# A change to a kernel

A Trainium2 kernel in raw Bass. Each change is traced through the code before it is run; then its result is given, and at the end why.

## The inputs

The reference program's inputs, by name, type and shape:

~~~text
x: float32 [1354, 256]
adj: float32 [1354, 1354]
L0_gnn_Wq: float32 [256, 256]
L0_gnn_bq: float32 [256]
L0_gnn_Wk: float32 [256, 256]
L0_gnn_bk: float32 [256]
L0_gnn_Wv: float32 [256, 256]
L0_gnn_bv: float32 [256]
L1_gnn_W_sa: float32 [256, 256]
L1_gnn_a_sa: float32 [1, 512]
L1_gnn_W_gcnb: float32 [256, 256]
L1_gnn_b_gcnb: float32 [256]
L1_gnn_Wa: float32 [1, 512]
L1_gnn_ba: float32 [1]
L1_gnn_Wb: float32 [1, 512]
L1_gnn_bb: float32 [1]
L2_gnn_W: float32 [256, 256]
L2_gnn_b: float32 [256]
L3_gnn_W: float32 [256, 256]
L3_gnn_U: float32 [256, 256]
~~~

## The kernel

This version passes the check below. Parts that the changes do not touch are left out, as marked.

~~~python
from contextlib import ExitStack
import concourse.bass as bass
from concourse import mybir
ALU = mybir.AluOpType
ACT = mybir.ActivationFunctionType
F32 = mybir.dt.float32
F32R = mybir.dt.float32r
AX_X = mybir.AxisListType.X
P = 128
N = 1354
D = 256
C = D // P
NB = -(-N // P)
# ... lines 14 to 16 left out
WA = D + 4
BANK = 512
SCORE_CHUNKS = [(0, 452), (452, 452), (904, N - 904)]
PAIRS = (NB + 1) // 2
XB = 3
PER_BANK = 4
P_CHUNKS = [(b * BANK, min((b + 1) * BANK, N)) for b in range(XB)]
# ... lines 24 to 29 stand in the diff
HALF_SCALE = 0.5 * D ** -0.5
def graph_layers_kernel(nc, x, adj, adjT, wq, wk, wvT, wsa, wgcn, w2, w3, w3T, u3T, asa, cols, rows, eye, out):
    with ExitStack() as ctx:
        def sb(name, shape, dt=F32):
            return ctx.enter_context(nc.sbuf_tensor(name, shape, dt))
        def ps(name, shape):
            return ctx.enter_context(nc.psum_tensor(name, shape, F32))
        def sem(name):
            return ctx.enter_context(nc.semaphore(name))
# ... lines 39 to 46 left out
        v_hi = sb("v_hi", [P, NB, W], F32R)
        v_lo = sb("v_lo", [P, NB, W], F32R)
        wa_hi = sb("wa_hi", [P, C, WA], F32R)
# ... lines 50 to 63 stand in the diff
        wlr = sb("wlr", [P, C, 2])
        bqk = sb("bqk", [P, C])
        bqc = sb("bqc", [P, 1])
        bq_rep = sb("bq_rep", [P, C, P])
        ident = sb("ident", [P, P])
# ... lines 69 to 82 left out
        vb_buf = sb("vb_buf", [P, 2, D])
        stats = sb("stats", [P, 6])
        mv = sb("mv", [P, 2])
        veps = sb("veps", [P, 1])
# ... lines 87 to 93 stand in the diff
        r_all = sb("r_all", [P, NB])
        mx3 = sb("mx3", [P, 4])
        mx = sb("mx", [P, 1])
# ... lines 97 to 111 left out
        slb = a_buf[0]
        s_pair = [s_buf, a_buf[1]]
        def h_block(i, layer):
# ... lines 115 to 122 stand in the diff
                      for h in (h_hi, h_lo)]
        wq_sb, wk_sb, w3T_sb, u3T_sb, gq, uw = [
            adjT_sb[:, n // 2, (n % 2) * C * D:(n % 2 + 1) * C * D].rearrange("p (c n) -> p c n", c=C)
            for n in range(6)]
        bv_row, b2_row, bg_row, bab = rows_sb[:, 0:D], rows_sb[:, D:2 * D], rows_sb[:, 2 * D:3 * D], rows_sb[:, 3 * D:]
        bq_col, bk_col = cols_sb[:, 0, :], cols_sb[:, 1, :]
        ps_s = ps("ps_s", [P, 3, BANK])
        ps_x = ps("ps_x", [P, XB, BANK])
        ps_o = ps("ps_o", [P, BANK])
        ps_t = ps("ps_t", [P, BANK])
        ps_pair = [ps_o, ps_t]
# ... lines 134 to 140 stand in the diff
        adj_in = [sem("adj_in0"), sem("adj_in1")]
        out_sent = sem("out_sent")
        passed = sem("passed")
        consts_set, pads_set, ident_in = sem("consts_set"), sem("pads_set"), sem("ident_in")
        prep_mm, prep_cp, prep_v = sem("prep_mm"), sem("prep_cp"), sem("prep_v")
        cols_in, wv_in, uw_set, gram_set = sem("cols_in"), sem("wv_in"), sem("uw_set"), sem("gram_set")
        w_hi_set, w_lo_set = sem("w_hi_set"), sem("w_lo_set")
        stats_done, mv_done, veps_set, ln_done = sem("stats_done"), sem("mv_done"), sem("veps_set"), sem("ln_done")
        z_done, zt_done, hhi_done, hlo_done = sem("z_done"), sem("zt_done"), sem("hhi_done"), sem("hlo_done")
        proj_done, biased = sem("proj_done"), sem("biased")
        vhi_done, vlo_done = sem("vhi_done"), sem("vlo_done")
        t_done, thi_done, tlo_done = sem("t_done"), sem("thi_done"), sem("tlo_done")
        scored, added, maxed, shifted, nb_done = (sem("scored"), sem("added"), sem("maxed"), sem("shifted"),
                                                  sem("nb_done"))
        exp_done, p_done, p_end_done, pt_done = sem("exp_done"), sem("p_done"), sem("p_end_done"), sem("pt_done")
        phi_done, plo_done, agg_done = sem("phi_done"), sem("plo_done"), sem("agg_done")
# ... lines 157 to 162 stand in the diff
                                                         sem("exp1_done"))
        nonzero_done, deg_mm = sem("nonzero_done"), sem("deg_mm")
        phi1_done, plo1_done, ahi_done, alo_done = sem("phi1_done"), sem("plo1_done"), sem("ahi_done"), sem("alo_done")
        xa_done, xb_done, t1_done = sem("xa_done"), sem("xb_done"), sem("t1_done")
        zz_done, t2_done, ez_done = sem("zz_done"), sem("t2_done"), sem("ez_done")
        al_set, ral_done, sal_done, z1_done, th_done, half_done, counted = (
            sem(n) for n in ("al_set", "ral_done", "sal_done", "z1_done", "th_done", "half_done", "counted"))
        x1_added, deg_done, mask2_done, agg2_done, x2_added = (sem("x1_added"), sem("deg_done"), sem("mask2_done"),
                                                               sem("agg2_done"), sem("x2_added"))
        from_one = [agg_done, proj_done, x1_added, agg2_done, ln_done, mv_done, th_done, vlo_done, x_added, hlo_done,
# ... lines 173 to 177 left out
        def wait(eng, s, value):
            if not (isinstance(value, int) and value <= 0):
                eng.wait_ge(s, value + 1 if any(s is t for t in from_one) else value)
# ... lines 181 to 190 left out
        def _(sp):
            def weight(dst, src, signal):
                sp.dma_start(dst, src.rearrange("(c p) n -> p c n", p=P)).then_inc(signal, 16)
            def x_part(part):
                b0, b1 = X_PARTS[part]
                sp.dma_start(x_sb[:, b0:b1, :],
                             x[b0 * P:b1 * P, :].rearrange("(b p) d -> p b d", p=P)).then_inc(x_in[part], 16)
            sp.dma_start(cols_sb[:, :, :], cols).then_inc(cols_in, 16)
# ... lines 199 to 203 left out
            sp.dma_start(ident[:, :], eye).then_inc(ident_in, 16)
            x_part(2)
            sp.wait_ge(pads_set, 1)
            sp.dma_start(x_sb[0:LAST, NB - 1, :], x[(NB - 1) * P:N, :]).then_inc(x_in[-1], 16)
            weight(w3T_sb[:, :, :], w3T, lw_in)
            weight(u3T_sb[:, :, :], u3T, lw_in)
            sp.dma_start(rows_sb[:, :], rows.partition_broadcast(P)).then_inc(v_in, 16)
            sp.dma_start(asa_sb[:, :, :], asa.partition_broadcast(P)).then_inc(v_in, 16)
            def adj_rows(i, u, half, a):
                base = 6 * a if u == 0 else 5 * a
                if a == 0:
                    if not isinstance(i, int) or i >= 2:
                        wait_apart(sp, added, 3 * i - 3)
                        wait_apart(sp, nonzero_done, i - 1)
                elif not isinstance(i, int) or i >= 2:
                    wait(sp, p_done, (XB - 1) * (i - 1))
                    wait_apart(sp, p_end_done, i - 1)
                sp.dma_start(a_buf[u][:, 0:N], adj[bass.ds(i * P, P), :]).then_inc(adj_in[u], 16)
            def adj_last(a):
                if a == 0:
                    wait(sp, added, 3 * (NB - 2))
                    wait(sp, nonzero_done, NB - 2)
                else:
                    wait(sp, p_done, (XB - 1) * (NB - 2))
                    wait(sp, p_end_done, NB - 2)
                sp.dma_start(a_buf[0][0:LAST, 0:N], adj[(NB - 1) * P:N, :]).then_inc(adj_in[0], 16)
            adj_rows(0, 0, 0, 0)
            adj_rows(1, 1, 0, 0)
            weight(wsa_sb[:, :, 0:D], wsa, v_in)
            weight(wg_sb[:, :, 0:D], wgcn, v_in)
            with sp.Fori(1, (NB - 1) // 2, 1) as k:
                for u in range(2):
                    adj_rows(2 * k + u, u, k, 0)
            adj_last(0)
            sp.wait_ge(prep_mm, 5)
            sp.wait_ge(w_lo_set, 2)
# ... lines 240 to 246 stand in the diff
            adj_rows(1, 1, 0, 1)
            with sp.Fori(1, (NB - 1) // 2, 1) as k:
                for u in range(2):
                    adj_rows(2 * k + u, u, k, 1)
            adj_last(1)
            def send(i):
                wait(sp, x_added, NB + i + 1)
                sp.dma_start(out[bass.ds(i * P, P), :], x_sb[:, i, :]).then_inc(out_sent, 16)
            with sp.Fori(0, NB - 1, 1) as i:
                send(i)
            wait(sp, x_added, 2 * NB)
            sp.dma_start(out[(NB - 1) * P:N, :], x_sb[0:LAST, NB - 1, :]).then_inc(out_sent, 16)
            sp.wait_ge(out_sent, 16 * NB)
        @block.gpsimd
        def _(pool):
# ... lines 262 to 266 left out
            def ln(i, base):
                wait_apart(pool, mv_done, base + i + 1)
                pool.tensor_scalar(veps[:, :], mv[:, 1:2], EPS, None, ALU.add).then_inc(veps_set, 1)
                pool.tensor_scalar(negmean[:, :], mv[:, 0:1], -1.0, None, ALU.mult)
# ... lines 271 to 273 left out
                pool.tensor_tensor(mr_all[:, i, 0:1], negmean[:, :], mr_all[:, i, 1:2], ALU.mult).then_inc(ln_done, 1)
            start_counts(pool, ln_done, x1_added)
            for part, (b0, b1) in enumerate(X_PARTS):
                b1 = NB if part == len(X_PARTS) - 1 else b1
                wait(pool, mv_done, b1)
                pool.tensor_scalar(mr_all[:, b0:b1, 1], mr_all[:, b0:b1, 1], EPS, None, ALU.add)
                pool.tensor_scalar(mr_all[:, b0:b1, 0], mr_all[:, b0:b1, 0], -1.0, None,
                                   ALU.mult).then_inc(veps_set, 1)
                pool.wait_ge(veps_set, part + 1)
                pool.tensor_tensor(mr_all[:, b0:b1, 1], mr_all[:, b0:b1, 1], mhalf[:, 0:1].broadcast_to((P, b1 - b0)),
                                   ALU.pow).then_inc(rstd_set, 1)
                pool.wait_ge(rstd_set, part + 1)
                pool.tensor_tensor(mr_all[:, b0:b1, 0], mr_all[:, b0:b1, 0], mr_all[:, b0:b1, 1],
                                   ALU.mult).then_inc(ln_done, b1 - b0)
            def count(i, rows):
                wait(pool, counted, i + 1)
                wait(pool, nonzero_done, i + 1)
                pool.tensor_tensor(cnt[0:rows, 0:N], f(cnt[0:rows, 0:N]), f(m_tmp[0:rows, 0:N]),
                                   ALU.add).then_inc(counted, 1)
# ... lines 293 to 296 left out
            pool.tensor_tensor(x_sb[:, :, :], x_sb[:, :, :], bv_row.unsqueeze(1).broadcast_to((P, NB, D)),
                               ALU.add).then_inc(bv_added, 1)
# ... lines 299 to 304 left out
                ln(i, NB)
            def sums(i, u, j0=0, j1=NB):
                if not isinstance(i, int) or i >= 2:
# ... lines 308 to 314 stand in the diff
                pool.tensor_tensor(at_lo[:, :], adjT_sb[:, i, :], f(at_hi[:, :]), ALU.subtract).then_inc(alo_done, 1)
            def add_half(i):
# ... lines 317 to 322 stand in the diff
            sums(0, 0, EARLY, NB).then_inc(sums_done, 1)
            sums(1, 1).then_inc(sums_done, 1)
            adj_lo(1)
            sums(2, 0).then_inc(sums_done, 1)
            def step1(i, u):
                inside = not isinstance(i, int)
                if inside or i + 3 < NB:
                    sums(i + 3, 1 - u).then_inc(sums_done, 1)
                if inside or i + 2 < NB:
                    adj_lo(i + 2)
# ... lines 333 to 338 stand in the diff
                step1(2 * k + 2, 0)
            for i in range(NB - 4, NB):
                step1(i, i % 2)
# ... lines 342 to 344 left out
            def plus_eye(i, u, half_i):
                wait(pool, adj_in[u], 16 * (half_i + 1 + (6 if u == 0 else 5)))
                pool.tensor_tensor(a_buf[u][:, bass.ds(i * P, P)], a_buf[u][:, bass.ds(i * P, P)], ident[:, :],
                                   ALU.add).then_inc(eye_added, 1)
            def times_s(i, u):
                for b, (at, end) in enumerate(P_CHUNKS[:-1]):
                    wait(pool, exp_done, XB * (NB + i) + b + 1)
                    pool.tensor_tensor(p_buf[:, at:end], p_buf[:, at:end], a_buf[u][:, at:end],
                                       ALU.mult).then_inc(p_done, 1)
# ... lines 354 to 361 left out
            pool.tensor_tensor(a_buf[0][:, (NB - 1) * P:N], a_buf[0][:, (NB - 1) * P:N], ident[:, 0:LAST],
                               ALU.add).then_inc(eye_added, 1)
# ... lines 364 to 366 left out
        def _(act):
            start_counts(act, th_done, t1_done)
            def split_w(dst, src):
                act.activation(dst, src, ACT.Copy).then_inc(w_hi_set, 1)
            def h_hi_part(i, layer):
# ... lines 372 to 374 left out
                act.activation(h_block(i, layer)[0], ps_x[:, i % 2, 0:D].rearrange("p (c n) -> p c n", c=C),
                               ACT.Relu).then_inc(hhi_done, 1)
            def z(i, layer):
                wait(act, ln_done, layer * NB + i + 1)
                if i >= 2:
                    wait(act, zt_done, layer * NB + i - 1)
# ... lines 381 to 394 stand in the diff
                h_hi_part(0, layer)
                z(2, layer)
                h_hi_part(1, layer)
                z(3, layer)
            def project_all(layer, others={}):
                for i in range(NB + 1):
                    if i in others:
                        others[i]()
                    if i + 2 < NB:
                        h_hi_part(i + 2, layer)
                    if i >= 1:
                        values(i - 1, layer)
                    if i + 4 < NB:
                        z(i + 4, layer)
            def t_hi_part(pair, n, a):
                wait(act, t_done, a * PAIRS + pair + 1)
                for c in range(C):
                    src = ps_t[:, c * D:c * D + n]
                    if a == 0:
                        ins = act.activation(t_hi[:, c, 0:n], src, ACT.Identity, bias=bqk[:, c:c + 1])
                    else:
                        ins = act.activation(t_hi[:, c, 0:n], src, ACT.Copy)
                ins.then_inc(thi_done, 1)
            def exp(i, u, a):
                wait(act, nb_done, a * NB + i + 1)
                wait(act, pt_done, XB * (a * NB + i))
                for b, (at, end) in enumerate(P_CHUNKS):
                    act.activation(p_buf[:, at:end], s_buf[:, at:end], ACT.Exp, bias=nb[:, 0:1],
                                   scale=1.0 if a else 2.0, accum_out=rowsum3[:, u, b:b + 1]).then_inc(exp_done, 1)
            def p_hi_part(i, a):
                for b in range(XB):
                    n = min(PER_BANK, NB - PER_BANK * b) * P
# ... lines 427 to 430 left out
                    act.activation(pt_hi[:, b * BANK:b * BANK + n], ps_x[:, b, 0:n], ACT.Copy).then_inc(phi_done, 1)
# ... lines 432 to 457 left out
            split_w(wb_hi[:, :, :], wv_sb[:, :, :])
            z(3, 0)
            def split_gq():
                act.wait_ge(prep_cp, 4)
                split_w(wa_hi[:, :, 0:D], gq)
            project_all(0, {2: split_gq, T_STEP + 1: lambda: t_hi_part(0, 2 * P, 0)})
            act.wait_ge(prep_mm, 4)
            act.activation(uw, ps_o[:, :].rearrange("p (c n) -> p c n", c=C), ACT.Copy).then_inc(uw_set, 1)
            def weights1():
                act.wait_ge(prep_v, 6)
                wait(act, proj_done, NB)
# ... lines 469 to 475 stand in the diff
                act.wait_ge(prep_mm, 5)
                act.activation(gram[:, :, :], ps_o[:, :].rearrange("p (c n) -> p c n", c=C),
                               ACT.Copy).then_inc(gram_set, 1)
            attention(0, set_gram, weights1)
            def adj_hi(i):
                wait(act, ahi_used, i)
                wait(act, alo_done, i)
                act.activation(at_hi[:, :], adjT_sb[:, i, :], ACT.Copy).then_inc(ahi_done, 1)
# ... lines 484 to 491 stand in the diff
                wait(act, plo1_done, i)
                act.activation(pt_hi[:, :], s_pair[u][:, :], ACT.Exp, scale=-1.0 / TINY).then_inc(phi1_done, 1)
                act.activation(p_buf[:, :], s_pair[u][:, :], ACT.Exp, scale=-1.0 / TINY).then_inc(exp1_done, 1)
            def gate_exp(i):
                wait(act, zz_done, 2 * i + 2)
                wait(act, al_set, 2 * i)
                act.activation(ez[:, :], zzb[:, :], ACT.Exp, scale=-1.0).then_inc(ez_done, 1)
            def t1(i, u):
                wait(act, sal_done, i + 1)
                wait(act, z1_done, i)
                act.activation(t1_buf[:, :], ps_xa[u][:, 0:D], ACT.Copy, scale=sal[:, 0:1]).then_inc(t1_done, 1)
            def tanh(i, u):
                wait(act, z1_done, i + 1)
                wait(act, x1_added, i)
                act.activation(th_buf[:, :], t2_buf[:, u, :], ACT.Tanh, scale=0.5).then_inc(th_done, 1)
                wait(act, th_done, i + 1)
# ... lines 508 to 513 stand in the diff
                gate_exp(i)
                if inside or i + 1 < NB:
                    exp1(i + 1, 1 - u)
                t1(i, u)
# ... lines 518 to 529 left out
            split_w(wa_hi[:, :, 0:D], w2_sb[:, :, :])
            first_h(2)
            gate_exp(NB - 1)
            project_all(2, {1: lambda: t1(NB - 1, 0), 2: lambda: tanh(NB - 1, 0)})
# ... lines 534 to 536 left out
            split_w(wa_hi[:, :, 0:D], gram[:, :, :])
            split_w(wb_hi[:, :, 0:D], w3_sb[:, :, :])
# ... lines 539 to 541 left out
            project_all(3, {T_STEP + 1: lambda: t_hi_part(0, 2 * P, 1)})
            attention(1)
        @block.vector
        def _(dve):
            def split_w(dst, src, hi, n):
                dve.wait_ge(w_hi_set, n)
                dve.tensor_tensor(dst, src, f(hi), ALU.subtract).then_inc(w_lo_set, 1)
# ... lines 549 to 554 left out
            def h_lo_part(i, layer):
                wait(dve, hhi_done, layer * NB + i + 1)
                hi, lo = h_block(i, layer)
                dve.scalar_tensor_tensor(out=lo, in0=ps_x[:, i % 2, 0:D].rearrange("p (c n) -> p c n", c=C),
                                         scalar=0.0, in1=f(hi), op0=ALU.max, op1=ALU.subtract).then_inc(hlo_done, 1)
            def bias(i):
# ... lines 561 to 576 stand in the diff
                    wait(dve, vhi_done, (4 * NB if layer else 0) + i + 1)
                    if layer == 0:
                        dve.tensor_scalar(r_all[:, i:i + 1], bank[:, D:D + 1], bqc[:, 0:1], None, ALU.add)
                    dve.tensor_tensor(v_lo[:, i, 0:D], bank[:, 0:D], f(v_hi[:, i, 0:D]),
                                      ALU.subtract).then_inc(vlo_done, 1)
                else:
                    wait(dve, vhi_done, 3 * NB + i + 1)
                    dve.tensor_tensor(v_lo[:, i, 0:D], vb_buf[:, u, :], f(v_hi[:, i, 0:D]),
                                      ALU.subtract).then_inc(vlo_done, 1)
# ... lines 586 to 588 left out
            def project_all(layer, others={}):
                for i in range(NB + 1):
                    if i in others:
                        others[i]()
                    if i + 2 < NB:
                        h_lo_part(i + 2, layer)
                    if i < NB and layer == 2:
                        bias(i)
                    if i >= 1:
                        v_lo_part(i - 1, layer)
            def t_lo_part(pair, n, a):
                wait(dve, thi_done, a * PAIRS + pair + 1)
                for c in range(C):
                    src = ps_t[:, c * D:c * D + n]
                    if a == 0:
                        ins = dve.scalar_tensor_tensor(out=t_lo[:, c, 0:n], in0=src, scalar=bqk[:, c:c + 1],
                                                       in1=f(t_hi[:, c, 0:n]), op0=ALU.add, op1=ALU.subtract)
                    else:
                        ins = dve.tensor_tensor(t_lo[:, c, 0:n], src, f(t_hi[:, c, 0:n]), ALU.subtract)
                ins.then_inc(tlo_done, 1)
            def mask_rows(i, u, half_i, a):
# ... lines 610 to 614 left out
                else:
                    wait(dve, eye_added, i + 1)
                    dve.tensor_scalar(m_buf[u][:, 0:N], a_buf[u][:, 0:N], 0.0, -BIG, ALU.is_le,
                                      ALU.mult).then_inc(mask3_done, 1)
            def add_adj(i, u, half_i, a):
# ... lines 620 to 625 left out
                for n, (at, size) in enumerate(SCORE_CHUNKS):
                    wait_apart(dve, scored, 3 * (a * NB + i) + n + 1)
                    dve.tensor_tensor_reduce(s_buf[:, at:at + size], ps_s[:, n, 0:size],
                                             extra[:, at:at + size] if a == 0 else f(extra[:, at:at + size]),
                                             1.0, -3.4e38, ALU.add, ALU.max, mx3[:, n:n + 1]).then_inc(added, 1)
# ... lines 631 to 633 left out
                if a == 0:
                    r = r_all[:, bass.ds(i, 1)]
                    dve.tensor_scalar(mr[:, :], mx[:, :], r, None, ALU.add).then_inc(shifted, 1)
                    wait(dve, shifted, i + 1)
                    dve.tensor_scalar(nb[:, :], mr[:, :], r, -2.0, ALU.subtract, ALU.mult).then_inc(nb_done, 1)
                else:
                    dve.tensor_scalar(nb[:, :], mx[:, :], -1.0, None, ALU.mult).then_inc(nb_done, 1)
            def times_s(i, u, a):
                if a:
# ... lines 643 to 645 left out
                    dve.tensor_tensor(p_buf[:, at:end], p_buf[:, at:end], a_buf[u][:, at:end],
                                      ALU.mult).then_inc(p_end_done, 1)
            def p_lo_part(i, a):
                for b in range(XB):
                    n = min(PER_BANK, NB - PER_BANK * b) * P
                    wait(dve, phi_done, XB * (a * NB + i) + b + 1)
                    dve.tensor_tensor(pt_lo[:, b * BANK:b * BANK + n], ps_x[:, b, 0:n],
                                      f(pt_hi[:, b * BANK:b * BANK + n]), ALU.subtract).then_inc(plo_done, 1)
            def add_out(i, u, a):
                wait(dve, exp_done, XB * (a * NB + i) + XB)
                wait(dve, rinv_done, a * NB + i)
                dve.tensor_reduce(rowsum[:, :], rowsum3[:, u, :], AX_X, ALU.add).then_inc(summed, 1)
# ... lines 658 to 662 left out
                dve.scalar_tensor_tensor(out=x_sb[:, i, :], in0=ps_o[:, 0:D], scalar=rinv[:, 0:1], in1=x_sb[:, i, :],
                                         op0=ALU.mult, op1=ALU.add).then_inc(x_added, 1)
# ... lines 665 to 711 left out
            dve.memset(halves[:, :], 0.5)
            dve.wait_ge(cols_in, 16)
            for c in range(C):
# ... lines 715 to 723 stand in the diff
                final = part == len(X_PARTS) - 1
                b1 = NB if final else b1
                dve.wait_ge(x_in[part], 32 if final else 16)
# ... lines 727 to 733 left out
            dve.tensor_scalar(wv_sb[:, :, D:D + 1], ps_x[:, 2, 0:C].unsqueeze(2), HALF_SCALE, None,
                              ALU.mult).then_inc(prep_cp, 1)
            first_h(0)
            dve.wait_ge(prep_mm, 2)
            dve.tensor_scalar(bqk[:, :], ps_x[:, 2, C:2 * C], HALF_SCALE, None, ALU.mult).then_inc(prep_cp, 1)
            dve.tensor_scalar(bqc[:, :], ps_x[:, 2, 2 * C:2 * C + 1], HALF_SCALE, None, ALU.mult).then_inc(prep_cp, 1)
            x_part_stats(1)
            split_w(wb_lo[:, :, :], wv_sb[:, :, :], wb_hi[:, :, :], 1)
            x_part_stats(2)
            def set_gq():
                dve.wait_ge(prep_mm, 3)
                dve.tensor_scalar(gq, ps_o[:, :].rearrange("p (c n) -> p c n", c=C), HALF_SCALE, None,
                                  ALU.mult).then_inc(prep_cp, 1)
            project_all(0, {1: set_gq, 4: lambda: split_w(wa_lo[:, :, 0:D], gq, wa_hi[:, :, 0:D], 2),
                            T_STEP + 1: lambda: t_lo_part(0, 2 * P, 0)})
            def weights1():
                dve.wait_ge(v_in, 64)
                for c in range(C):
# ... lines 752 to 767 stand in the diff
                if j1 < NB:
                    dve.wait_ge(early_sums, 1)
                else:
                    wait(dve, sums_done, i + 1)
                return dve.scalar_tensor_tensor(out=s_pair[u][:, at], in0=adjT_sb[:, i, at], scalar=0.0,
                                                in1=s_pair[u][:, at], op0=ALU.is_equal, op1=ALU.add)
# ... lines 774 to 776 left out
            project_all(1, {NB: masked_early})
            def leaky(i, u):
                wait(dve, masked_done, i + 1)
                dve.scalar_tensor_tensor(out=s_pair[u][:, :], in0=s_pair[u][:, :], scalar=0.01, in1=s_pair[u][:, :],
                                         op0=ALU.mult, op1=ALU.max).then_inc(leaky_done, 1)
# ... lines 782 to 785 left out
            def gates_in(i, u):
# ... lines 787 to 789 left out
                dve.tensor_tensor(zz[:, :], ps_xb[u][:, D:W], ext_all[:, i, :], ALU.add).then_inc(zz_done, 1)
                dve.tensor_tensor(t2_buf[:, u, :], ps_xb[u][:, 0:D], bg_row, ALU.add).then_inc(t2_done, 1)
                wait(dve, zz_done, 2 * i + 1)
                dve.tensor_scalar(zzb[:, :], zz[:, :], -87.0, None, ALU.max).then_inc(zz_done, 1)
            def gate(i, u):
# ... lines 795 to 797 left out
                dve.tensor_scalar(al[:, 0:2], ez[:, :], 1.0, None, ALU.add).then_inc(al_set, 1)
                dve.tensor_scalar(al[:, 2:3], ps_xa[u][:, D:D + 1], EPS, None, ALU.add).then_inc(al_set, 1)
# ... lines 800 to 804 left out
                dve.tensor_tensor(sal[:, :], ral[:, 0:1], ral[:, 2:3], ALU.mult).then_inc(sal_done, 1)
            def join(i, u):
                wait(dve, t1_done, i + 1)
                wait(dve, t2_done, i + 1)
                dve.scalar_tensor_tensor(out=t2_buf[:, u, :], in0=t2_buf[:, u, :], scalar=ral[:, 1:2], in1=t1_buf[:, :],
                                         op0=ALU.mult, op1=ALU.add).then_inc(z1_done, 1)
            def stats1(i):
                wait_apart(dve, x1_added, i + 1)
                ln_stats(i, 2 * NB)
# ... lines 814 to 819 left out
            def step1(i, u):
# ... lines 821 to 826 left out
                if inside or i >= 1:
                    stats1(i - 1)
                if inside or i + 1 < NB:
                    p1_lo(i + 1)
                join(i, u)
            step1(0, 0)
            with dve.Fori(0, (NB - 3) // 2, 1) as k:
# ... lines 834 to 852 stand in the diff
                dve.tensor_scalar(m_buf[u][:, :], adjT_sb[:, i, :], 0.0, None, ALU.not_equal).then_inc(mask2_done, 1)
            def out2(i, u):
                wait(dve, agg2_done, i + 1)
                dve.scalar_tensor_tensor(out=x_sb[:, i, :], in0=ps_pair[u][:, 0:D], scalar=rdeg[:, bass.ds(i, 1)],
                                         in1=x_sb[:, i, :], op0=ALU.mult, op1=ALU.add).then_inc(x2_added, 1)
                wait_apart(dve, x2_added, i + 1)
                ln_stats(i, 3 * NB)
            dve.wait_ge(deg_done, 2)
# ... lines 861 to 868 stand in the diff
                    out2(2 * k + u, u)
            mask2(NB - 1, 0)
            out2(NB - 3, 0)
# ... lines 872 to 874 left out
            project_all(3, {T_STEP + 1: lambda: t_lo_part(0, 2 * P, 1)})
            attention(1)
        @block.tensor
        def _(pe):
            start_counts(pe, agg_done, proj_done, agg2_done, hi_used, hi1_used, ahi_used)
            def weight_product(out_ap, lhsT, rhs):
                for m in range(C):
                    for c in range(C):
                        ins = pe.matmul(out_ap[:, m * D:(m + 1) * D], lhsT[:, c, m * P:(m + 1) * P], rhs[:, c, :],
                                        start=(c == 0), stop=(c == C - 1))
                ins.then_inc(prep_mm, 1)
            def transpose_z(i, layer):
# ... lines 887 to 890 left out
                for c in range(C):
                    ins = pe.transpose(ps_x[:, u, c * P:(c + 1) * P], z_buf[:, u, c * P:(c + 1) * P], ident[:, :])
                ins.then_inc(zt_done, 1)
            def weight_column(col, w, b):
                for m in range(C):
                    for c in range(C):
                        ins = pe.matmul(ps_x[:, 2, col + m:col + m + 1], w[:, c, m * P:(m + 1) * P], b[:, c:c + 1],
                                        start=(c == 0), stop=(c == C - 1))
                return ins
            pe.wait_ge(w_in, 32)
            pe.wait_ge(prep_v, 1)
# ... lines 902 to 907 left out
            for c in range(C):
                ins = pe.matmul(ps_x[:, 2, 2 * C:2 * C + 1], bq_rep[:, c, :], bk_col[:, c:c + 1],
                                start=(c == 0), stop=(c == C - 1))
# ... lines 911 to 923 stand in the diff
                    return ins
                if layer == 0:
# ... lines 926 to 940 stand in the diff
                else:
                    ins = product(bank[:, 0:D], h, [(w[0][:, 0:D], w[1][:, 0:D]) for w in wb])
                ins.then_inc(proj_done, 1)
            def project_all(layer, weights, others={}):
                pe.wait_ge(w_lo_set, weights)
                for i in range(NB):
                    if i + 2 < NB:
                        transpose_z(i + 2, layer)
                    project(i, layer)
                    if i in others:
                        others[i]()
            def make_t(pair, at, n, a):
                wait(pe, tlo_done, a * PAIRS + pair)
                for m in range(C):
                    for c in range(C):
                        ins = products(pe, ps_t[:, m * D:m * D + n],
                                       (wa_hi[:, c, m * P:(m + 1) * P], wa_lo[:, c, m * P:(m + 1) * P]),
                                       (hT[0][:, c, bass.ds(at, n)], hT[1][:, c, bass.ds(at, n)]), c == 0, c == C - 1)
                ins.then_inc(t_done, 1)
            def score(i, u, pair, a, first=False):
                wait(pe, tlo_done, a * PAIRS + pair + 1)
                mine = slice(u * P, (u + 1) * P)
                for n, (at, size) in enumerate(SCORE_CHUNKS):
                    if first and n == 1:
                        wait(pe, vlo_done, 5 * NB if a else NB)
                    wait(pe, added, 3 * (a * NB + i - 1) + n + 1)
                    for c in range(C):
                        ins = products(pe, ps_s[:, n, 0:size], (t_hi[:, c, mine], t_lo[:, c, mine]),
                                       (hT[0][:, c, at:at + size], hT[1][:, c, at:at + size]), c == 0, c == C - 1)
                    ins.then_inc(scored, 1)
            def transpose_p(i, a):
                for b in range(XB):
# ... lines 973 to 979 left out
                    n = min(PER_BANK, NB - PER_BANK * b)
                    for t in range(n):
                        j = PER_BANK * b + t
                        ins = pe.transpose(ps_x[:, b, t * P:(t + 1) * P], p_buf[:, j * P:(j + 1) * P], ident[:, :])
                    ins.then_inc(pt_done, 1)
            def weighted(out_ap, p, v, wait_lo, hi_sem):
                for j in range(NB):
                    at = slice(j * P, (j + 1) * P)
                    pe.matmul(out_ap, p[0][:, at], v[0](j), start=(j == 0), stop=False)
                    ins = pe.matmul(out_ap, p[0][:, at], v[1](j), start=False, stop=False)
                ins.then_inc(hi_sem, 1)
                wait_lo()
                for j in range(NB):
                    ins = pe.matmul(out_ap, p[1][:, j * P:(j + 1) * P], v[0](j), start=False, stop=(j == NB - 1))
                return ins
# ... lines 995 to 1003 left out
            def attention(a, after_first=None, before_last_lo=None):
                wait(pe, vlo_done, (5 * NB if a else NB) - 1)
# ... lines 1006 to 1024 left out
                aggregate(NB - 3, a)
                transpose_p(NB - 2, a)
                score(NB - 1, 0, PAIRS - 1, a)
                aggregate(NB - 2, a)
# ... lines 1029 to 1035 stand in the diff
            pe.wait_ge(prep_cp, 4)
            weight_product(ps_o, u3T_sb, w3T_sb)
            def layer3_weights():
                pe.wait_ge(uw_set, 1)
                weight_product(ps_o, w3T_sb, uw)
            def first_z(layer):
# ... lines 1042 to 1048 stand in the diff
                if later:
                    wait(pe, t2_done, i - 1)
                    wait(pe, zz_done, 2 * i - 2)
                weighted(ps_xb[u][:, 0:W], (at_hi, at_lo), (lambda j: g[0][:, j, :], lambda j: g[1][:, j, :]),
                         lambda: wait(pe, alo_done, i + 1), ahi_used).then_inc(xb_done, 1)
                if between:
                    between()
                wait(pe, phi1_done, i + 1)
                if later:
# ... lines 1058 to 1071 stand in the diff
                    aggregate1(2 * k + u, u)
            first_z(2)
# ... lines 1074 to 1080 stand in the diff
                    wait(pe, x2_added, i - 1)
                for j in range(NB):
                    for part in (v_hi, v_lo):
                        ins = pe.matmul(ps_pair[u][:, 0:D], m_buf[u][:, j * P:(j + 1) * P], part[:, j, 0:D],
                                        start=(j == 0 and part is v_hi), stop=(j == NB - 1 and part is v_lo))
                ins.then_inc(agg2_done, 1)
            wait(pe, vlo_done, 4 * NB)
            aggregate2(0, 0)
            aggregate2(1, 1)
            with pe.Fori(1, NB // 2, 1) as k:
                for u in range(2):
# ... lines 1092 to 1098 stand in the diff
    import numpy as _np
    import concourse.bacc as _bacc
    from concourse import mybir as _mybir
# ... lines 1102 to 1127 left out
~~~

## The check

Each version is built for the chip and then run in the instruction-level simulator with its race detector on. The run must end, and the outputs must be finite and agree with the reference within bounds. A version can fail by a data race, a semaphore race, a deadlock, NaN or inf, wrong values, a read of memory that it has not written, or a refusal by the build. The simulator fills memory that was never written with NaN and refuses most reads of bytes that still belong to an earlier tile.

## Change 1, to the kernel above

~~~diff
--- before.py
+++ after.py
@@ -24,6 +24,7 @@
 X_PARTS = [(0, 3), (3, 7), (7, NB - 1)]
 EPS = 1e-5
 BIG = 3.0e38
+LEFT_STEP = 6
 EARLY = NB - 3
 T_STEP = 5
 TINY = 2.0 ** -60
@@ -50,14 +51,11 @@
         wa_lo = sb("wa_lo", [P, C, WA], F32R)
         wb_hi = sb("wb_hi", [P, C, W], F32R)
         wb_lo = sb("wb_lo", [P, C, W], F32R)
-        wl_hi = sb("wl_hi", [P, C, P], F32R)
-        wl_lo = sb("wl_lo", [P, C, P], F32R)
         wv_sb = sb("wv_sb", [P, C, W])
         wsa_sb = sb("wsa_sb", [P, C, WA])
         wg_sb = sb("wg_sb", [P, C, W])
         gram = sb("gram", [P, C, D])
         x_stats = sb("x_stats", [P, NB, 6])
-        wl_sb = sb("wl_sb", [P, C, P])
         asa_sb = sb("asa_sb", [P, 2, D])
         rows_sb = sb("rows_sb", [P, 3 * D + 2])
         cols_sb = sb("cols_sb", [P, 6, C])
@@ -87,7 +85,7 @@
         mhalf = sb("mhalf", [P, 1])
         negmean = sb("negmean", [P, 1])
         mr_all = sb("mr_all", [P, NB, 2])
-        right_all = sb("right_all", [P, NB])
+        sides = sb("sides", [P, 2, NB])
         ext_all = sb("ext_all", [P, NB, 2])
         ones = sb("ones", [P, 1])
         halves = sb("halves", [P, 1])
@@ -115,8 +113,8 @@
             if layer in (0, 3):
                 return [t[:, :, i * P:(i + 1) * P] for t in hT]
             return [t[:, i % 3, :, :] for t in (h_hi, h_lo)]
-        def v_bank(i, layer):
-            return ps_s[:, i % 2 if layer == 1 else i % 3, :]
+        def v_bank(i):
+            return ps_s[:, i % 3, :]
         m_tmp, cnt = m_buf
         w2_sb, w3_sb = wv_sb[:, :, 0:D], wg_sb[:, :, 0:D]
         t_hi, t_lo = [h[:, 0:2, :, :].rearrange("p a c n -> p (a c n)").rearrange("p (c n) -> p c n", c=C)
@@ -134,7 +132,7 @@
         ps_g = [ps_t, ps_o]
         ps_xa = [ps_o[:, :], ps_s[:, 0, :]]
         ps_xb = [ps_t[:, :], ps_s[:, 1, :]]
-        ps_left = [ps_s[:, 2, :], ps_x[:, 2, :]]
+        LEFT_BANKS = [ps_x[:, 2, :], ps_x[:, 1, :], ps_s[:, 2, :]]
         x_in = [sem(f"x_in{part}") for part in range(len(X_PARTS))]
         w_in, v_in, lw_in, adjT_in = (sem(n) for n in ("w_in", "v_in", "lw_in", "adjT_in"))
         w2_in, w3_in = sem("w2_in"), sem("w3_in")
@@ -157,6 +155,7 @@
         hi_used, hi1_used, ahi_used = sem("hi_used"), sem("hi1_used"), sem("ahi_used")
         rinv_done, x_added = sem("rinv_done"), sem("x_added")
         rstd_set, early_sums = sem("rstd_set"), sem("early_sums")
+        left_done, slb_set = sem("left_done"), sem("slb_set")
         bv_added, summed = sem("bv_added"), sem("summed")
         eye_added, mask3_done = sem("eye_added"), sem("mask3_done")
         sums_done, masked_done, leaky_done, exp1_done = (sem("sums_done"), sem("masked_done"), sem("leaky_done"),
@@ -240,7 +239,7 @@
             sp.dma_start(adjT_sb[:, :, :], adjT.rearrange("b p n -> p b n")).then_inc(adjT_in, 16)
             sp.wait_ge(w_lo_set, 2)
             sp.dma_start(w2_sb, w2.rearrange("(c p) n -> p c n", p=P)).then_inc(w2_in, 16)
-            sp.wait_ge(w_lo_set, 5)
+            sp.wait_ge(w_lo_set, 4)
             sp.dma_start(w3_sb, w3.rearrange("(c p) n -> p c n", p=P)).then_inc(w3_in, 16)
             sp.wait_ge(exp1_done, NB)
             adj_rows(0, 0, 0, 1)
@@ -308,7 +307,7 @@
                     wait(pool, exp1_done, i - 1)
                 return pool.tensor_tensor(tiles(s_pair[u][:, :])[:, j0:j1, :],
                                           slb[:, bass.ds(i * P, P)].unsqueeze(1).broadcast_to((P, j1 - j0, P)),
-                                          right_all[:, j0:j1].unsqueeze(2).broadcast_to((P, j1 - j0, P)), ALU.add)
+                                          sides[:, 0, j0:j1].unsqueeze(2).broadcast_to((P, j1 - j0, P)), ALU.add)
             def adj_lo(i):
                 wait(pool, xb_done, i)
                 wait(pool, ahi_done, i + 1)
@@ -317,6 +316,7 @@
                 wait(pool, half_done, i + 1)
                 pool.tensor_tensor(x_sb[:, i, :], x_sb[:, i, :], th_buf[:, :], ALU.add).then_inc(x1_added, 1)
             adj_lo(0)
+            wait(pool, slb_set, 1)
             wait(pool, vlo_done, NB + 2 * EARLY)
             sums(0, 0, 0, EARLY).then_inc(early_sums, 1)
             wait(pool, vlo_done, 3 * NB)
@@ -333,6 +333,7 @@
                 if inside or i >= 1:
                     ln(i - 1, 2 * NB)
                 add_half(i)
+            wait(pool, slb_set, len(LEFT_BANKS))
             step1(0, 0)
             with pool.Fori(0, (NB - 5) // 2, 1) as k:
                 step1(2 * k + 1, 1)
@@ -381,14 +382,13 @@
                 act.activation(z_buf[:, i % 2, :], x_sb[:, i, :], ACT.Identity, bias=mr_all[:, i, 0:1],
                                scale=mr_all[:, i, 1:2]).then_inc(z_done, 1)
             def values(i, layer):
-                u, bank = i % 2, v_bank(i, layer)
+                u, bank = i % 2, v_bank(i)
                 if layer == 2:
                     wait(act, biased, i + 1)
                     act.activation(v_hi[:, i, 0:D], vb_buf[:, u, :], ACT.Copy).then_inc(vhi_done, 1)
                 else:
                     wait(act, proj_done, layer * NB + i + 1)
                     if layer == 1:
-                        act.activation(slb[:, i * P:(i + 1) * P], ps_left[u][:, 0:P], ACT.Copy, scale=TINY)
                         act.activation(g[0][:, i, :], ps_g[u][:, 0:W], ACT.Copy).then_inc(vhi_done, 1)
                     act.activation(v_hi[:, i, 0:D], bank[:, 0:D], ACT.Copy).then_inc(vhi_done, 1)
             def first_h(layer):
@@ -469,7 +469,6 @@
                 act.wait_ge(t_done, PAIRS)
                 split_w(wa_hi[:, :, :], wsa_sb[:, :, :])
                 split_w(wb_hi[:, :, :], wg_sb[:, :, :])
-                split_w(wl_hi[:, :, :], wl_sb[:, :, :])
                 z(0, 1)
                 z(1, 1)
             def set_gram():
@@ -484,8 +483,13 @@
             def first_adj():
                 act.wait_ge(adjT_in, 16)
                 adj_hi(0)
+            def copy_left(part):
+                n = min(PER_BANK, NB - PER_BANK * part) * P
+                act.wait_ge(left_done, part + 1)
+                act.activation(slb[:, part * BANK:part * BANK + n], LEFT_BANKS[part][:, 0:n],
+                               ACT.Copy).then_inc(slb_set, 1)
             first_h(1)
-            project_all(1, {2: first_adj})
+            project_all(1, {2: first_adj, LEFT_STEP + 2: lambda: copy_left(0)})
             def exp1(i, u):
                 wait(act, leaky_done, i + 1)
                 wait(act, hi1_used, i)
@@ -508,6 +512,8 @@
                 act.activation(th_buf[:, :], th_buf[:, :], ACT.Identity, bias=halves[:, 0:1],
                                scale=0.5).then_inc(half_done, 1)
             exp1(0, 0)
+            copy_left(1)
+            copy_left(2)
             adj_hi(1)
             def step1(i, u):
                 inside = not isinstance(i, int)
@@ -561,16 +567,16 @@
                 u = i % 2
                 wait(dve, proj_done, 2 * NB + i + 1)
                 wait(dve, vlo_done, 3 * NB + i - 1)
-                dve.tensor_tensor(vb_buf[:, u, :], v_bank(i, 2)[:, 0:D], b2_row, ALU.add).then_inc(biased, 1)
+                dve.tensor_tensor(vb_buf[:, u, :], v_bank(i)[:, 0:D], b2_row, ALU.add).then_inc(biased, 1)
             def v_lo_part(i, layer):
-                u, bank = i % 2, v_bank(i, layer)
+                u, bank = i % 2, v_bank(i)
                 if layer == 1:
                     wait(dve, vhi_done, NB + 2 * i + 1)
                     dve.tensor_tensor(g[1][:, i, :], ps_g[u][:, 0:W], f(g[0][:, i, :]), ALU.subtract).then_inc(
                         vlo_done, 1)
                     wait(dve, vhi_done, NB + 2 * i + 2)
-                    dve.tensor_scalar(right_all[:, bass.ds(i, 1)], bank[:, D:D + 1], TINY, None, ALU.mult)
-                    dve.tensor_tensor(ext_all[:, i, :], bank[:, D + 1:D + 3], bab, ALU.add)
+                    dve.tensor_scalar(sides[:, :, i], bank[:, D:D + 2], TINY, None, ALU.mult)
+                    dve.tensor_tensor(ext_all[:, i, :], bank[:, D + 2:WA], bab, ALU.add)
                     dve.tensor_tensor(v_lo[:, i, 0:D], bank[:, 0:D], f(v_hi[:, i, 0:D]),
                                       ALU.subtract).then_inc(vlo_done, 1)
                 elif layer in (0, 3):
@@ -715,9 +721,8 @@
                 dve.tensor_copy(bq_rep[:, c, :], bq_col[:, c:c + 1].broadcast_to((P, P)))
             dve.tensor_copy(wg_sb[:, :, D:D + 1], cols_sb[:, 2, :].unsqueeze(2))
             dve.tensor_copy(wg_sb[:, :, D + 1:W], cols_sb[:, 4, :].unsqueeze(2))
-            dve.tensor_copy(wsa_sb[:, :, D + 1:D + 2], cols_sb[:, 3, :].unsqueeze(2))
-            dve.tensor_copy(wsa_sb[:, :, D + 2:D + 3], cols_sb[:, 5, :].unsqueeze(2))
-            dve.memset(wsa_sb[:, :, D + 3:WA], 0.0).then_inc(prep_v, 1)
+            dve.tensor_copy(wsa_sb[:, :, D + 2:D + 3], cols_sb[:, 3, :].unsqueeze(2))
+            dve.tensor_copy(wsa_sb[:, :, D + 3:WA], cols_sb[:, 5, :].unsqueeze(2)).then_inc(prep_v, 1)
             start_counts(dve, rinv_done, plo_done, mv_done, vlo_done, x_added, hlo_done, t2_done, zz_done)
             def x_part_stats(part):
                 b0, b1 = X_PARTS[part]
@@ -752,16 +757,14 @@
                     for s in range(2):
                         dve.wait_ge(prep_v, 1 + 2 * c + s)
                         dve.tensor_tensor_reduce(vb_buf[:, s, :], wsa_sb[:, c, 0:D],
-                                                 asa_sb[:, s, :], 1.0, 0.0, ALU.mult, ALU.add,
+                                                 asa_sb[:, 1 - s, :], 1.0, 0.0, ALU.mult, ALU.add,
                                                  wlr[:, c, s:s + 1]).then_inc(prep_v, 1)
                 dve.wait_ge(prep_v, 5)
-                dve.tensor_copy(wl_sb[:, :, :], wlr[:, :, 0:1].broadcast_to((P, C, P)))
-                dve.tensor_copy(wsa_sb[:, :, D:D + 1], wlr[:, :, 1:2]).then_inc(prep_v, 1)
+                dve.tensor_copy(wsa_sb[:, :, D:D + 2], wlr[:, :, :]).then_inc(prep_v, 1)
             def split_weights1():
                 dve.wait_ge(prep_v, 6)
                 split_w(wa_lo[:, :, :], wsa_sb[:, :, :], wa_hi[:, :, :], 3)
                 split_w(wb_lo[:, :, :], wg_sb[:, :, :], wb_hi[:, :, :], 4)
-                split_w(wl_lo[:, :, :], wl_sb[:, :, :], wl_hi[:, :, :], 5)
             attention(0, weights1, split_weights1, lambda: first_h(1))
             def masked(i, u, j0=0, j1=NB):
                 at = slice(j0 * P, j1 * P)
@@ -834,19 +837,18 @@
                 step1(2 * k + 1, 1)
                 step1(2 * k + 2, 0)
             step1(NB - 2, 1)
-            split_w(wa_lo[:, :, 0:D], w2_sb[:, :, :], wa_hi[:, :, 0:D], 6)
+            split_w(wa_lo[:, :, 0:D], w2_sb[:, :, :], wa_hi[:, :, 0:D], 5)
             first_h(2)
             gates_in(NB - 1, 0)
             def end_gates():
                 gate(NB - 1, 0)
-                stats1(NB - 2)
             def degrees():
                 dve.wait_ge(deg_mm, 1)
                 dve.tensor_copy(deg[:, 0:NB - 1], ps_x[:, 2, 0:NB - 1])
                 dve.tensor_copy(deg[0:LAST, NB - 1:NB], ps_x[0:LAST, 2, NB - 1:NB]).then_inc(deg_done, 1)
                 dve.wait_ge(deg_done, 1)
                 dve.reciprocal(rdeg[:, :], deg[:, :]).then_inc(deg_done, 1)
-            project_all(2, {1: end_gates, 2: lambda: join(NB - 1, 0), 4: lambda: stats1(NB - 1), 6: degrees})
+            project_all(2, {0: end_gates, 1: lambda: stats1(NB - 2), 2: lambda: join(NB - 1, 0), 4: lambda: stats1(NB - 1), 6: degrees})
             def mask2(i, u):
                 if not isinstance(i, int) or i >= 2:
                     wait(dve, agg2_done, i - 1)
@@ -861,8 +863,8 @@
             wait(dve, exp1_done, NB)
             mask2(0, 0)
             mask2(1, 1)
-            split_w(wa_lo[:, :, 0:D], gram[:, :, :], wa_hi[:, :, 0:D], 7)
-            split_w(wb_lo[:, :, 0:D], w3_sb[:, :, :], wb_hi[:, :, 0:D], 8)
+            split_w(wa_lo[:, :, 0:D], gram[:, :, :], wa_hi[:, :, 0:D], 6)
+            split_w(wb_lo[:, :, 0:D], w3_sb[:, :, :], wb_hi[:, :, 0:D], 7)
             with dve.Fori(0, (NB - 3) // 2, 1) as k:
                 for u in range(2):
                     mask2(2 * k + u + 2, u)
@@ -911,13 +913,13 @@
             ins.then_inc(prep_mm, 1)
             weight_product(ps_o, wq_sb, wk_sb)
             def project(i, layer):
-                u, bank = i % 2, v_bank(i, layer)
+                u, bank = i % 2, v_bank(i)
                 wait(pe, hlo_done, layer * NB + i + 1)
                 if layer != 1 and i >= 3:
                     wait(pe, vlo_done, {0: 0, 2: 3 * NB, 3: 4 * NB}[layer] + i - 2)
                 hi, lo = h_block(i, layer)
-                h, wa, wb, wl = ([(w[0][:, c, :], w[1][:, c, :]) for c in range(C)]
-                                 for w in ((hi, lo), (wa_hi, wa_lo), (wb_hi, wb_lo), (wl_hi, wl_lo)))
+                h, wa, wb = ([(w[0][:, c, :], w[1][:, c, :]) for c in range(C)]
+                             for w in ((hi, lo), (wa_hi, wa_lo), (wb_hi, wb_lo)))
                 def product(out_ap, lhs, rhs):
                     for c in range(C):
                         ins = products(pe, out_ap, lhs[c], rhs[c], c == 0, c == C - 1)
@@ -926,15 +928,12 @@
                     ins = product(bank[:, 0:W], h, wb)
                 elif layer == 1:
                     if i >= 2:
-                        wait(pe, vhi_done, NB + 2 * (i - 2) + 1)
-                    product(ps_left[u][:, 0:P], wl, h)
-                    if i >= 2:
                         wait(pe, vlo_done, NB + 2 * (i - 2) + 1)
                     if i == 1:
                         wait(pe, x_added, NB)
                     product(ps_g[u][:, 0:W], h, wb)
-                    if i >= 2:
-                        wait(pe, vlo_done, NB + 2 * (i - 2) + 2)
+                    if i >= 3:
+                        wait(pe, vlo_done, NB + 2 * (i - 3) + 2)
                     ins = product(bank[:, 0:WA], h, wa)
                 elif layer == 2:
                     ins = product(bank[:, 0:D], h, [(w[0][:, 0:D], w[1][:, 0:D]) for w in wa])
@@ -1029,7 +1028,7 @@
                 transpose_p(NB - 1, a)
                 aggregate(NB - 1, a, before_last_lo)
             def first_t(a):
-                pe.wait_ge(w_lo_set, 8 if a else 2)
+                pe.wait_ge(w_lo_set, 7 if a else 2)
                 make_t(0, 0, 2 * P, a)
             project_all(0, 1, {T_STEP: lambda: first_t(0)})
             pe.wait_ge(lw_in, 32)
@@ -1042,7 +1041,14 @@
                 transpose_z(0, layer)
                 transpose_z(1, layer)
             attention(0, layer3_weights, lambda: first_z(1))
-            project_all(1, 5)
+            def lay_left(part):
+                blocks = range(part * PER_BANK, min((part + 1) * PER_BANK, NB))
+                wait(pe, vlo_done, NB + 2 * (blocks[-1] + 1))
+                for n, j in enumerate(blocks):
+                    ins = pe.transpose(LEFT_BANKS[part][:, n * P:(n + 1) * P],
+                                       sides[:, 1, j:j + 1].broadcast_to((P, P)), ident[:, :])
+                ins.then_inc(left_done, 1)
+            project_all(1, 4, {LEFT_STEP: lambda: lay_left(0)})
             def aggregate1(i, u, between=None):
                 later = not isinstance(i, int) or i >= 2
                 wait(pe, ahi_done, i + 1)
@@ -1058,14 +1064,17 @@
                     wait(pe, t1_done, i - 1)
                 weighted(ps_xa[u][:, 0:W], (pt_hi, pt_lo), (lambda j: v_hi[:, j, :], lambda j: v_lo[:, j, :]),
                          lambda: wait(pe, plo1_done, i + 1), hi1_used).then_inc(xa_done, 1)
-            wait(pe, vhi_done, 3 * NB)
+            pe.wait_ge(slb_set, 1)
             pe.wait_ge(counted, NB + 1)
             for j in range(NB):
                 w = min(P, N - j * P)
                 ins = pe.matmul(ps_x[0:w, 2, j:j + 1], f(cnt[:, j * P:j * P + w]), ones[:, :], start=True, stop=True)
             ins.then_inc(deg_mm, 1)
+            lay_left(1)
             wait(pe, vlo_done, 3 * NB - 1)
-            aggregate1(0, 0, lambda: wait(pe, vlo_done, 3 * NB))
+            def rest_of_left():
+                lay_left(2)
+            aggregate1(0, 0, rest_of_left)
             aggregate1(1, 1)
             with pe.Fori(1, (NB - 1) // 2, 1) as k:
                 for u in range(2):
@@ -1074,7 +1083,7 @@
             aggregate1(NB - 1, 0)
             wait(pe, t1_done, NB - 1)
             wait(pe, t2_done, NB - 1)
-            project_all(2, 6)
+            project_all(2, 5)
             def aggregate2(i, u):
                 wait(pe, mask2_done, i + 1)
                 if not isinstance(i, int) or i >= 2:
@@ -1092,7 +1101,7 @@
                     aggregate2(2 * k + u, u)
             first_z(3)
             aggregate2(NB - 1, 0)
-            project_all(3, 8, {T_STEP: lambda: first_t(1)})
+            project_all(3, 7, {T_STEP: lambda: first_t(1)})
             attention(1)
 _INS = ["x", "adj", "adjT", "wq", "wk", "wvT", "wsa", "wgcn", "w2", "w3", "w3T", "u3T", "asa", "cols", "rows", "eye"]
 def kernel(**inputs):
~~~

### Trace

1. Hunks in diff order.
 - `LEFT_STEP = 6` is added.
 - `wl_hi`, `wl_lo`, `wl_sb` are dropped. `right_all` becomes `sides` [P,2,NB].
 - `v_bank(i)` is always `ps_s[:, i % 3, :]`. `ps_left` is replaced by `LEFT_BANKS` = ps_x bank 2, ps_x bank 1, ps_s bank 2.
 - Semaphores `left_done` and `slb_set` are new.
 - The SP wait for the w3 load goes from `w_lo_set` 5 to 4.
 - Pool: `sums` reads `sides[:, 0]`, with waits on `slb_set` 1 and 3.
 - ACT: no slb copy in `values`, no wl split; `copy_left` is called at step 8 and twice after `exp1(0, 0)`.
 - DVE: `sides` and `ext_all` are written from columns D..D+3. The `wsa_sb` columns move, the asa index becomes `1 - s`, split numbers drop by one, `end_gates` moves to step 0 and `stats1(NB-2)` to step 1.
 - PE: `project` loses the left product, bank reuse is at distance 3, `lay_left` is added, the wait `vhi_done` 3*NB becomes `slb_set` 1, and `w_lo_set` counts drop.

2. Sizes: N=1354, NB=11, LAST=74, C=2, WA=260, EARLY=8. SBUF use falls: three [P,2,128] buffers go, 3 KiB per partition, and `sides` adds 44 bytes.

3. Column meaning. Does any column hold the wrong vector?
 - `wlr[:, c, s]` now uses `asa_sb[:, 1 - s, :]`, so index 0 is asa 1 and index 1 is asa 0. Formerly index 1 (asa 1) went to column D and then to `right_all`, while index 0 (asa 0) fed `wl_sb`, the left side.
 - Now `wsa_sb[:, :, D:D + 2]` is right, left. `sides[:, :, i]` from `bank[:, D:D + 2]` gives row 0 right, row 1 left.
 - `sums` reads row 0 and `lay_left` reads row 1.
 - cols 3 and 5 move to D+2 and D+3, and `ext_all` reads `bank[:, D + 2:WA]`, width 2.
 - All 260 columns of `wsa_sb` have a writer, so the removed memset leaves no hole. The meaning agrees.

4. `prep_v`. The increment moves from the memset to the last `tensor_copy`, still 1. Four reductions bring 5 and the copy brings 6. Both the ACT and DVE splits wait for 6. The count holds.

5. Split numbering.
 - ACT increments `w_hi_set` for wv (1), gq (2), wsa (3), wg (4), w2 (5), gram (6), w3 (7).
 - DVE waits 1, 2, 3, 4, 5, 6, 7 in the same order, giving `w_lo_set` 1..7.
 - PE waits 1, 2, 4, 5, 7, 7.
 - SP overwrites `wg_sb` after `w_lo_set` 4, which is the wg low split; that split itself waited for the high split. Both readers of `wg_sb` are finished.

6. Layer 1 bank reuse. Can PE overwrite a bank before it is read?
 - For i=3, bank 0, the wait is `vlo_done` NB+2, block 0's second increment. That DVE op follows `wait(dve, vhi_done, NB + 2 * i + 2)`, so ACT's read of the bank is also finished.
 - i=6 waits NB+8 (block 3). i=10, bank 1, waits NB+16 (block 7).
 - For i=0 the earlier content is layer 0 scores. PE's last transposes of p depend on exp, which depends on `nb_done` and hence on the additions that read all three banks. Banks 1 and 2 additionally follow the `x_added` NB wait at i=1.
 - `ps_g` alternates and is guarded by NB+2(i-2)+1, the low part of g two blocks back. Closed by those waits.

7. `lay_left(0)`, after `project(6)`.
 - Blocks are 0..3 and the wait is `vlo_done` NB+8, block 3's second increment.
 - `sides[:, :, i]` is written by DVE two instructions before the incrementing one, with no signal of its own. Could its write still be in flight? The Trainium skill's VectorE page warns that the drain between DVE ops does not make a back-to-back read safe without a semaphore, but it found the semaphore, or one intervening DVE op, to remove the staleness. Here PE reads behind the semaphore, whose increment sits on a later DVE instruction than the `sides` write. That covers block 3 and the earlier blocks alike.
 - Bank ps_x 2 was last used by layer 0's p transposes. Their low copies precede the final aggregate, hence `x_added` NB.
 - Layer 1's z transposes use `u`, banks 0 and 1 only.

8. Is the transpose right and legal? The input is `sides[:, 1, j:j+1].broadcast_to((P, P))`, in[p,f]=left[p], so out[f,p]=left[p]: every partition holds the left row, as the old product gave. Partitions step one row and the free step is 0. Input, identity and PSUM output are all fp32. Four 128-column outputs fill one bank exactly; the last part fills 384 columns. Each transpose overwrites its own columns and nothing accumulates. TINY is already in `sides`, so a plain Copy is right; values scaled by 2^-60 stay in fp32's normal range.

9. Does `copy_left(0)` at ACT step 8 deadlock?
 - PE needs z(8), issued at ACT step 4, h block 6 from step 4, and values up to block 4, from step 5. All precede step 8.
 - DVE's v_lo of block 3 is at its step 4.
 - At DVE step 11 `masked_early` waits `early_sums`. Pool needs `slb_set` 1 and `vlo_done` NB+16 (blocks 0..7, done by DVE step 8). No cycle.

10. After the projection.
 - PE waits `slb_set` 1, so ACT has read ps_x bank 2 before the degree matmuls write it.
 - `lay_left(1)` then writes ps_x bank 1. Its last readers were h block 9, covered by `hlo_done` before `project(9)`. Block 10 is in bank 0.
 - `lay_left(2)` waits 3*NB, so ps_s bank 2 (block 8) is read out, and so are block 9's bank 0 and block 10's bank 1, before `ps_xa[1]` and `ps_xb[1]`.
 - It also supplies the wait on the v values that the replaced lambda gave. The first `ps_xb[0]` product is guarded by 3*NB-1, the g part of block 10.

11. Cycle through `copy_left(2)`?
 - ACT runs exp1(0), `copy_left(1)`, `copy_left(2)`, `adj_hi(1)`.
 - `lay_left(2)` follows the first xb product, which needs `ahi_done` 1 (`first_adj`) and `alo_done` 1 (Pool's `adj_lo(0)`, before its slb waits). It precedes the phi1 wait.
 - exp1(0) needs `sums_done` 1, from Pool before `adj_lo(1)`. Pool may then sit in `adj_lo(1)` for `ahi_done` 2, but `copy_left` needs nothing later from Pool.
 - Pool's wait for `slb_set` 3 comes after `sums(2)`. The chain unwinds.

12. slb coverage and reuse.
 - sums(0..2) read columns 0..383, inside part 0 (0..511). sums(3) onward follow `slb_set` 3.
 - Parts 1 and 2 write 512..1023 and 1024..1407, the old range.
 - The adjacency reload into `a_buf[0]` waits `exp1_done` NB, after all sums.
 - Reuse of ps_x bank 1 by `first_z(2)` lies behind aggregates that depend on sums beyond `slb_set` 3.
 - `slb_set` and `left_done` count from zero, each with one incrementing engine. Part of `from_one` is left out, but these names are new and the diff does not touch that list.

13. Moved gates. `end_gates` at step 0 needs `ez_done` from ACT's `gate_exp(NB - 1)`, before ACT's `project_all(2)`, and the last xa product, before PE's. `stats1(NB - 2)` stays at step 1, still after the gate. `t1(NB - 1)` at ACT step 1 receives `sal_done` earlier. The gate's inner waits are left out; the relative order gate, join is kept.

14. Weighing. No fault was found in counts, banks or column meaning. The riskiest new access is `lay_left(2)` into ps_s bank 2 from inside `aggregate1(0, 0, …)`, closed by `wait(pe, vlo_done, NB + 2 * (blocks[-1] + 1))` = 3*NB. The remaining doubt is the builder's treatment of the broadcast transpose operand and the lines left out. The forecast is a pass.

Verdict before the run: it passes the check (chance of passing: 84 in 100).

### Result

The version passed the check.

## Why change 1 passed

A near version failed with a data race:

~~~text
PsumBankConflict: PSUM bank conflict (core 0): PE WRITE(ps_s) and the earlier Activation READ(ps_s) both use PSUM bank 2, partitions 0-31, and nothing orders them: the earlier instruction is Activation instruction #159 and engine PE is only synchronized with Activation instructions through #158.
Prior Instruction I-874 : ACT Activation out=[dt.float32r@v_hi_set+2064:[[2838, 128], [1, 256]]] in=[dt.float32@ps_s_set+1024:[[1536, 128], [1, 256]], 0, 1, 0] func=ActivationFunctionType.Copy  update:S[vhi_done]++1
[cut]
~~~

From that version to this one:

~~~diff
--- before.py
+++ after.py
@@ -133,5 +133,5 @@
         ps_xa = [ps_o[:, :], ps_s[:, 0, :]]
         ps_xb = [ps_t[:, :], ps_s[:, 1, :]]
-        LEFT_BANKS = [ps_x[:, 2, :], ps_s[:, 2, :], ps_x[:, 1, :]]
+        LEFT_BANKS = [ps_x[:, 2, :], ps_x[:, 1, :], ps_s[:, 2, :]]
         x_in = [sem(f"x_in{part}") for part in range(len(X_PARTS))]
         w_in, v_in, lw_in, adjT_in = (sem(n) for n in ("w_in", "v_in", "lw_in", "adjT_in"))
~~~

The easiest place to break is `lay_left`, whose PE transposes overwrite banks that earlier work used; of the three, only ps_s bank 2 held layer 1 projections. Project block i uses `ps_s[:, i % 3, :]`, so ps_s bank 2 last holds block 8. `lay_left(part)` waits only for its own blocks: NB+8 for part 0, NB+16 for part 1 (block 7), NB+22 = 33 for part 2 (block 10), before `from_one` adds 1.

`LEFT_BANKS = [ps_x[:, 2, :], ps_x[:, 1, :], ps_s[:, 2, :]]` puts ps_s bank 2 behind 33, past block 8's second increment at NB+18. Part 1 takes ps_x bank 1, whose last layer 1 user, h block 9, is covered by the `hlo_done` wait in `project(9)`.

The near version swaps those two entries, so part 1 writes ps_s bank 2 behind NB+16. The message's earlier access writes `v_hi_set+2064`; with W = 258 that is block 8. `project(10)` waits NB+17, block 8's g part, so PE is ordered after the g copy but not the v copy that follows it: through #158, not #159.

The deciding rule, that two engines may not touch one bank and quadrant unordered, comes from the message, and the Trainium skill's PSUM page agrees. The schedule of waits comes from the code.

On a chip. No chip run of this version is shown, and a pass in the simulator leaves that open.

The trace in hindsight. The forecast was right. Step 10 decided it: it paired "ps_s bank 2 (block 8)" with the 3*NB wait and ps_x bank 1 with h block 9; step 14 named that same access and its wait as the riskiest. It did not work out that NB+16 would have been too weak there, which the near run shows. The bank counts NB+8, NB+16 and 3*NB recount correctly, as do the `w_lo_set` waits and the column meanings. The pass settles for the checker the doubt about the broadcast transpose operand. Step 13 rested on left-out lines of `gate`, step 12 partly on the cut end of `from_one`, and step 8's normal range on unseen input magnitudes.

To carry over. When a PSUM bank that rotates among blocks is reused for a later write, find the last block that used that bank and check that the writer's wait covers that block's last read by every engine, not merely the blocks whose data the writer consumes.
